# A change to a kernel

A Trainium2 kernel in raw Bass. Each change is traced through the code before it is run; then its result is given, and at the end why.

## The inputs

From the reference program:

~~~python
kernel_name = 'mk_rec_standalone_d1_rec_r8_6c65bb'
~~~

The reference program's inputs, by name, type and shape:

~~~text
r_dense_x: float32 [512, 13]
r_cat_idx: int32 [512, 26]
L0_rec_emb_table: float32 [26, 12500, 128]
L0_rec_Wd1: float32 [13, 512]
L0_rec_bd1: float32 [512]
L0_rec_Wd2: float32 [512, 256]
L0_rec_bd2: float32 [256]
L0_rec_Wdf: float32 [256, 128]
L0_rec_bdf: float32 [128]
L0_rec_Wt1: float32 [479, 1024]
L0_rec_bt1: float32 [1024]
L0_rec_Wt2: float32 [1024, 1024]
L0_rec_bt2: float32 [1024]
L0_rec_Wt3: float32 [1024, 512]
L0_rec_bt3: float32 [512]
L0_rec_Wt4: float32 [512, 256]
L0_rec_bt4: float32 [256]
L0_rec_Wo: float32 [256, 1]
L0_rec_bo: float32 [1]
~~~

## The kernel

This version passes the check below. Lines that stand in the diff are not repeated here, as marked.

~~~python
import concourse.bass as bass
from concourse import mybir
from contextlib import ExitStack
F32 = mybir.dt.float32
F32R = mybir.dt.float32r
I32 = mybir.dt.int32
U32 = mybir.dt.uint32
ALU = mybir.AluOpType
ACT = mybir.ActivationFunctionType
P = 128
N_CAT, N_CONT, E, VOCAB = 26, 13, 128, 12500
BATCH = 512
TILES = BATCH // P
BOT = [N_CONT, 512, 256, E]
NZ = N_CAT + 1
HALF = NZ // 2
PAIRS = NZ * HALF
PAIR_CHUNKS = 3
IC = NZ // PAIR_CHUNKS
PC = IC * HALF
TOP = [PAIRS + E, 1024, 1024, 512, 256]
M1, M2, M3 = (n // P for n in TOP[1:4])
# ... lines 23 to 31 stand in the diff
ACT_ZT, DVE_ZT = 5, 3
# ... lines 33 to 45 stand in the diff
for _name, _n in (("bd1", 4), ("bd2", 2), ("bdf", 1), ("bt1", M1), ("bo", 1)):
    COLS[_name] = _at
    _at += _n
N_SMALL = _at
ROW2, ROW3, ROW4, ROWO = 0, TOP[2], TOP[2] + TOP[3], TOP[2] + TOP[3] + TOP[4]
N_ROWS = ROWO + TOP[4]
def at_least(engine, sem, n):
    if n > 0:
        engine.wait_ge(sem, n)
def build(nc, x_t, cat_idx, emb, small, rows_in, wd1, wd2, wdf, wt1, wt2, wt3, wt4, out):
    ctx = ExitStack()
    with ctx:
        def sb(name, shape, dt=F32, where=ctx):
            return where.enter_context(nc.sbuf_tensor(name, shape, dt))
        def pb(name, shape, dt=F32):
            return ctx.enter_context(nc.psum_tensor(name, shape, dt))
        def sem(name):
            return ctx.enter_context(nc.semaphore(name))
        w1 = sb("w1", [P, PAIR_CHUNKS, TOP[1]])
        w2h = sb("w2h", [P, M1, TOP[2]], F32R)
        w3h = sb("w3h", [P, M2, TOP[3]], F32R)
        with ExitStack() as whole:
            w2 = sb("w2", [P, M1, TOP[2]], where=whole)
            w3 = sb("w3", [P, M2, TOP[3]], where=whole)
        w2l = sb("w2l", [P, M1, TOP[2]], F32R)
        w3l = sb("w3l", [P, M2, TOP[3]], F32R)
        w4 = sb("w4", [P, M3, TOP[4]])
        sm = sb("sm", [P, N_SMALL])
# ... lines 74 to 80 stand in the diff
        pre = sb("pre", [P, TILES, M1, P])
        ident = sb("ident", [P, P])
        row_of = sb("row_of", [P, TILES, N_CAT], I32)
# ... lines 84 to 104 stand in the diff
        a2l = sb("a2l", [P, M2, P], F32R)
        xc = act[:, 0, :][0:N_CONT, :]
        wd1_sb = a3[:].rearrange("p a b -> p (a b)")[0:N_CONT, :]
        flat_pre = pre[:].rearrange("p t m b -> p (t m b)")
        h1 = flat_pre[:, 0:4 * BATCH].rearrange("p (m b) -> p m b", m=4)
        h2 = flat_pre[:, 4 * BATCH:6 * BATCH].rearrange("p (m b) -> p m b", m=2)
        tp = pb("tp", [P, 2, 512])
        gp = pb("gp", [P, 4, 512])
        mp = pb("mp", [P, 2, 512])
        idx_in = sem("idx_in")
        bottom_in = sem("bottom_in")
        small_in = sem("small_in")
        wd2_in = sem("wd2_in")
        w1d_in = sem("w1d_in")
        w1_in = [sem(f"w1_in{c}") for c in range(PAIR_CHUNKS)]
        w4_in = sem("w4_in")
        rows_sem = sem("rows_sem")
        w_in = [sem(f"w_in{n}") for n in range(SPLIT_LOADS)]
        base_made = sem("base_made")
        ident_made = sem("ident_made")
        zeroed = sem("zeroed")
        idx_step = sem("idx_step")
        gathered = [[sem(f"gathered{p}_{g}") for g in range(NG)] for p in range(2)]
        bot_ready = sem("bot_ready")
        bot_out = sem("bot_out")
        pre_ready = sem("pre_ready")
        pre_out = sem("pre_out")
        w_hi = sem("w_hi")
        w_lo = sem("w_lo")
        ft_ready = sem("ft_ready")
# ... lines 135 to 142 stand in the diff
        pairs_ready = sem("pairs_ready")
        xt_ready = sem("xt_ready")
        l1_ready = sem("l1_ready")
        l1_out = sem("l1_out")
        a1_hi = sem("a1_hi")
        a1_lo = sem("a1_lo")
        l2_ready = sem("l2_ready")
        a2_hi = sem("a2_hi")
        a2_lo = sem("a2_lo")
        l3_ready = sem("l3_ready")
        raw_ready = sem("raw_ready")
        turned = sem("turned")
        a3_ready = sem("a3_ready")
# ... lines 156 to 176 stand in the diff
            return zt[:, :, :, f0:f0 + nf].rearrange(order)
# ... lines 178 to 186 stand in the diff
            k = 2 * (n - M1)
            return [w[:, k:k + 2, :].rearrange("p k n -> p (k n)") for w in (w3, w3h, w3l)]
        block = ctx.enter_context(nc.Block())
        @block.sync
        def _(sp):
            sp.dma_start(idx[:], cat_idx.rearrange("(t p) c -> p t c", p=P)).then_inc(idx_in, 16)
            sp.dma_start(wd1_sb[:], wd1).then_inc(bottom_in, 16)
            sp.dma_start(xc[:], x_t).then_inc(bottom_in, 16)
            sp.dma_start(sm[:], small).then_inc(small_in, 16)
            sp.dma_start(wd2_sb[:], wd2.rearrange("(k p) n -> p k n", p=P)).then_inc(wd2_in, 16)
            sp.wait_ge(idx_step, 4)
            sp.dma_start(wdf_sb[:], wdf.rearrange("(k p) n -> p k n", p=P)).then_inc(wd2_in, 16)
            def load_to_split(n):
                dst = split_weights(n)[0]
                if n < M1:
                    src = wt2[n * P:(n + 1) * P, :]
                else:
                    k = 2 * (n - M1)
                    src = wt3[k * P:(k + 2) * P, :].rearrange("(k p) n -> p k n", p=P)
                    dst = dst.rearrange("p (k n) -> p k n", k=2)
                sp.dma_start(dst, src).then_inc(w_in[n], 16)
            load_to_split(0)
            sp.dma_start(w1d[:], wt1[PAIRS:PAIRS + E, :]).then_inc(w1d_in, 16)
            for n in range(1, M1):
                if n >= 3:
                    sp.wait_ge(w_in[n - 2], 16)
                load_to_split(n)
            for c in range(PAIR_CHUNKS):
                if c < 2:
                    sp.wait_ge(w_in[M1 - 2 + c], 16)
                else:
                    sp.wait_ge(w1_in[0], 16)
                sp.dma_start(w1[0:PC, c, :], wt1[c * PC:(c + 1) * PC, :]).then_inc(w1_in[c], 16)
            for n in range(M1, SPLIT_LOADS):
                sp.wait_ge(w1_in[2] if n < M1 + 2 else w_in[n - 2], 16)
# ... lines 222 to 231 stand in the diff
            pool.memset(ident[:], 0.0).then_inc(ident_made, 1)
            pool.wait_ge(ident_made, 1)
            pool.affine_select(out=ident[:], in_=ident[:], compare_op=ALU.not_equal, fill=1.0, base=0,
                               pattern=[[-1, P]], channel_multiplier=1).then_inc(ident_made, 1)
            pool.wait_ge(idx_step, 4)
            for t in range(TILES):
                for f in range(N_CAT):
                    n = N_CAT * t + f
                    if n >= RING:
                        before, was = divmod(n - RING, N_CAT)
                        pool.wait_ge(ft_ready, NG * before + was // ZG + 1)
                    pool.indirect_dma_start(
                        out=rows[:, n % RING, :], out_offset=None, in_=emb.rearrange("c v e -> (c v) e"),
                        in_offset=bass.IndirectOffsetOnAxis(ap=row_of[:, t, f:f + 1].bitcast(U32), axis=0),
                    ).then_inc(gathered[t % 2][f // ZG], 16)
        @block.tensor
        def _(pe):
            def bottom():
                pe.wait_ge(bottom_in, 32)
                n = 0
                for m in range(4):
                    at_least(pe, bot_out, n - 1)
                    pe.matmul(mp[:, n % 2, :], wd1_sb[:, m * P:(m + 1) * P], xc[:], start=True, stop=True).then_inc(bot_ready, 1)
                    n += 1
                pe.wait_ge(wd2_in, 32)
                for m in range(2):
                    at_least(pe, bot_out, n - 1)
                    for k in range(4):
                        if m == 0:
                            pe.wait_ge(bot_out, k + 1)
                        last = pe.matmul(mp[:, n % 2, :], wd2_sb[:, k, m * P:(m + 1) * P], h1[:, k, :], start=(k == 0), stop=(k == 3))
                    last.then_inc(bot_ready, 1)
                    n += 1
                for k in range(2):
                    pe.wait_ge(bot_out, 4 + k + 1)
                    last = pe.matmul(mp[:, n % 2, :], wdf_sb[:, k, :], h2[:, k, :], start=(k == 0), stop=(k == 1))
                last.then_inc(bot_ready, 1)
            def dense_products(m):
                if m == 0:
                    pe.wait_ge(bot_out, 7)
                elif m >= 2:
                    pe.wait_ge(pre_out, m - 1)
                pe.matmul(mp[:, (m + 1) % 2, :], w1d[:, m * P:(m + 1) * P], dense_t[:], start=True, stop=True).then_inc(pre_ready, 1)
# ... lines 275 to 313 stand in the diff
                    for g in FEATURES_1[t].get(m, ()):
                        transpose_features(t + 1, g)
                    if m == 0:
                        pe.wait_ge(xt_ready, t + 1)
                    for k in range(PAIR_CHUNKS):
                        last = pe.matmul(tp[:, m // 4, (m % 4) * P:(m % 4 + 1) * P], w1[0:PC, k, m * P:(m + 1) * P], xt[0:PC, k, :],
# ... lines 320 to 329 stand in the diff
                    pe.wait_ge(w_lo, M1)
                at_least(pe, z4_ready, t)
                for n in range(PRODUCTS_2):
                    for g in FEATURES_2[t].get(n, ()):
                        transpose_features(t + 1, g)
                    if n == TURN_2:
                        turn(t, 0)
                    h, k, part = n // (3 * M1), n % (3 * M1) // 3, n % 3
                    cols = slice(h * HALF2, (h + 1) * HALF2)
                    if h == 0 and k % 4 == 0 and part == 0:
                        pe.wait_ge(a1_hi, 2 * t + k // 4 + 1)
                    if h == 0 and k % 4 == 0 and part == 2:
                        pe.wait_ge(a1_lo, 2 * t + k // 4 + 1)
                    a, w = ((a1h, w2h), (a1h, w2l), (a1l, w2h))[part]
                    last = pe.matmul(mp[:, h, :], a[:, k, :], w[:, k, cols], start=(k == 0 and part == 0), stop=(k == M1 - 1 and part == 2))
                    if k == M1 - 1 and part == 2:
                        last.then_inc(l2_ready, 1)
# ... lines 347 to 357 stand in the diff
                        pe.wait_ge(a2_hi, 2 * t + k // 4 + 1)
                    if k % 4 == 0 and part == 2:
# ... lines 360 to 370 stand in the diff
                for k in range(M3):
                    if t < TILES - 1 and k == 0:
                        pe.wait_ge(a3_ready, t + 1)
                    if t == TILES - 1 and k % 2 == 0:
                        pe.wait_ge(a3_ready, t + 1 + k // 2)
                    last = pe.matmul(mp[:, 1, 0:TOP[4]], a3[:, k, :], w4[:, k, :], start=(k == 0), stop=(k == M3 - 1))
                last.then_inc(l4_ready, 1)
            bottom()
            pe.wait_ge(ident_made, 2)
            for g in range(2):
                transpose_features(0, g)
            pe.wait_ge(w1d_in, 16)
            for m in range(4):
                dense_products(m)
            transpose_features(0, 2)
            for m in range(4, M1):
# ... lines 387 to 394 stand in the diff
            pe.wait_ge(pre_out, M1)
# ... lines 396 to 409 stand in the diff
            layer_3(t)
            for h in range(2):
                pe.wait_ge(raw_ready, 3 * t + 2 + h + 1)
                for c in range(2):
# ... lines 414 to 419 stand in the diff
                weights, high, _ = split_weights(n)
                sc.wait_ge(w_in[n], 16)
                sc.copy(high, weights).then_inc(w_hi, 1)
            def bottom_out(n):
                name, m, dst = (("bd1", n, h1[:, n, :]) if n < 4 else ("bd2", n - 4, h2[:, n - 4, :]) if n < 6 else ("bdf", 0, dense_t[:]))
                sc.wait_ge(bot_ready, n + 1)
                sc.activation(dst, mp[:, n % 2, :], ACT.Relu, bias=bias(name, m)).then_inc(bot_out, 1)
            def dense_products_out(m):
                sc.wait_ge(pre_ready, m + 1)
                sc.activation(pre[:, :, m, :], mp[:, (m + 1) % 2, :].rearrange("p (t b) -> p t b", t=TILES), ACT.Identity,
                              bias=bias("bt1", m)).then_inc(pre_out, 1)
            def features(t, g):
                sc.wait_ge(ft_ready, NG * t + g + 1)
                sc.copy(zt_features(g), transposed(g)).then_inc(zt_act, 1)
                if g == 0:
                    if t == 0:
# ... lines 436 to 453 stand in the diff
            def layer_2_hi(t, h):
                sc.wait_ge(turned, 3 * t + h + 1)
# ... lines 456 to 465 stand in the diff
            for n in range(4):
                bottom_out(n)
            split_hi(0)
            split_hi(1)
            bottom_out(4)
            split_hi(2)
            split_hi(3)
            bottom_out(5)
            split_hi(4)
            bottom_out(6)
            sc.wait_ge(zeroed, 2)
            features(0, 0)
            for m in range(4):
                dense_products_out(m)
            features(0, 2)
            for m in range(4, M1):
                dense_products_out(m)
                if m % 2:
# ... lines 484 to 494 stand in the diff
            for t in range(TILES - 1):
                for m in range(M1):
# ... lines 497 to 534 stand in the diff
            ve.tensor_scalar(idx_clip[:], idx[:], float(-VOCAB), float(VOCAB - 1), ALU.max, ALU.min).then_inc(idx_step, 1)
            ve.wait_ge(idx_step, 1)
            ve.tensor_scalar(idx_neg[:], idx_clip[:], 0.0, float(VOCAB), ALU.is_lt, ALU.mult).then_inc(idx_step, 1)
            ve.wait_ge(idx_step, 2)
            ve.tensor_tensor(idx[:], idx_clip[:], idx_neg[:], ALU.add).then_inc(idx_step, 1)
# ... lines 540 to 547 stand in the diff
                ve.tensor_tensor(low, weights, high.bitcast(F32), ALU.subtract).then_inc(w_lo, 1)
# ... lines 549 to 566 stand in the diff
                ve.wait_ge(l1_ready, 2 * t + h + 1)
                ve.tensor_tensor(act[:, h, :], tp[:, h, :], pre[:, t, 4 * h:4 * h + 4, :].rearrange("p m b -> p (m b)"), ALU.add).then_inc(l1_out, 1)
            def layer_1_lo(t, h):
                ve.wait_ge(a1_hi, 2 * t + h + 1)
                ve.scalar_tensor_tensor(out=a1l[:, 4 * h:4 * h + 4, :].rearrange("p m b -> p (m b)"), in0=act[:, h, :], scalar=0.0,
                                        in1=a1h[:, 4 * h:4 * h + 4, :].rearrange("p m b -> p (m b)").bitcast(F32),
                                        op0=ALU.max, op1=ALU.subtract).then_inc(a1_lo, 1)
            def layer_2_sum(t, h):
                ve.wait_ge(l2_ready, 2 * t + h + 1)
                ve.tensor_tensor(raw[:, h, :], mp[:, h, :], bc[:, ROW2 + h * HALF2:ROW2 + (h + 1) * HALF2], ALU.add).then_inc(raw_ready, 1)
            def layer_2_lo(t, h):
                ve.wait_ge(a2_hi, 2 * t + h + 1)
                ve.scalar_tensor_tensor(out=a2l[:, 4 * h:4 * h + 4, :].rearrange("p m b -> p (m b)"), in0=tp[:, h, :], scalar=0.0,
                                        in1=a2h[:, 4 * h:4 * h + 4, :].rearrange("p m b -> p (m b)").bitcast(F32),
                                        op0=ALU.max, op1=ALU.subtract).then_inc(a2_lo, 1)
            def layer_3_sum(t):
                ve.wait_ge(l3_ready, t + 1)
                ve.tensor_tensor(raw[:, 0, :], mp[:, 0, :], bc[:, ROW3:ROW3 + TOP[3]], ALU.add).then_inc(raw_ready, 1)
            def last_layers(t):
                ve.wait_ge(l4_ready, t + 1)
                ve.tensor_tensor(z4[:, 0, :], mp[:, 1, 0:TOP[4]], bc[:, ROW4:ROW4 + TOP[4]], ALU.add).then_inc(z4_ready, 1)
                ve.wait_ge(z4_ready, t + 1)
                ve.scalar_tensor_tensor(out=z4[:, 1, :], in0=z4[:, 0, :], scalar=0.0, in1=bc[:, ROWO:ROWO + TOP[4]], op0=ALU.max,
                                        op1=ALU.mult, accum_out=logits[:, t:t + 1]).then_inc(logits_ready, 1)
            for n in range(5):
                split_lo(n)
            features(0, 1)
            for n in range(5, 7):
# ... lines 595 to 605 stand in the diff
            ve.wait_ge(rows_sem, 16)
            for t in range(TILES - 1):
                for m in range(M1):
# ... lines 609 to 618 stand in the diff
                    if n == PRODUCTS_2 // 2:
                        layer_2_sum(t, 0)
                    for g in FEATURES_2[t].get(n, ()):
                        if g % 2:
                            features(t + 1, g)
                    if n == TURN_2:
                        layer_2_lo(t, 0)
                layer_2_sum(t, 1)
                for n in range(PRODUCTS_3):
# ... lines 628 to 645 stand in the diff
            ve.wait_ge(l3_ready, t + 1)
            for h in range(2):
                ve.tensor_tensor(raw[:, 0, 2 * h * P:2 * (h + 1) * P], mp[:, 0, 2 * h * P:2 * (h + 1) * P],
                                 bc[:, ROW3 + 2 * h * P:ROW3 + 2 * (h + 1) * P], ALU.add).then_inc(raw_ready, 1)
            last_layers(t)
def pair_rows():
    rows = []
    for i in range(NZ):
        for d in range(1, HALF + 1):
            lo, hi = sorted((i, (i + d) % NZ))
            rows.append(lo * (2 * NZ - lo - 1) // 2 + hi - lo - 1)
    return rows
def kernel(**inputs):
    import numpy as np
    import concourse.bacc as bacc
    from concourse.bass_utils import run_bass_kernel_spmd as run
    a = {k.replace("L0_rec_", ""): np.asarray(v) for k, v in inputs.items()}
    small = np.concatenate([np.broadcast_to(a[n], (P, 1)) if n == "bo" else a[n].reshape(-1, P).T for n in COLS], axis=1)
    order = pair_rows() + list(range(PAIRS, PAIRS + E))
    laid_out = {
        "x_t": a["r_dense_x"].T, "cat_idx": a["r_cat_idx"], "emb": a["emb_table"], "small": small,
# ... lines 667 to 673 stand in the diff
        arrays[f"in_{name}"] = x
        args.append(nc.dram_tensor(f"in_{name}", x.shape, mybir.dt.from_np(x.dtype), kind="ExternalInput").ap())
    args.append(nc.dram_tensor("out_0", (BATCH, 1), F32, kind="ExternalOutput").ap())
    build(nc, *args)
    r = run(nc, [arrays], core_ids=[0])
    return r.results[0]["out_0"]
~~~

## The check

Each version is built for the chip and then run in the instruction-level simulator with its race detector on. The run must end, and the outputs must be finite and agree with the reference within bounds. A version can fail by a data race, a semaphore race, a deadlock, NaN or inf, wrong values, a read of memory that it has not written, or a refusal by the build. The simulator fills memory that was never written with NaN and refuses most reads of bytes that still belong to an earlier tile.

## Change 1, to the kernel above

~~~diff
--- before.py
+++ after.py
@@ -23,9 +23,7 @@
 HALF2 = TOP[2] // 2
 Q = 4
 GROUPS = P // Q
-ROUNDS = 4
-ROUND = GROUPS // ROUNDS
-BANK = ROUND // 2
+SQ = 32
 ZG = 4
 Z_GROUPS = [(f, min(ZG, N_CAT - f)) for f in range(0, N_CAT, ZG)]
 NG = len(Z_GROUPS)
@@ -33,13 +31,14 @@
 RING = 38
 PRODUCTS_2, PRODUCTS_3 = 6 * M1, 3 * M2
 FEATURES_1 = [{1: [0], 3: [1], 6: [2]}, {0: [0], 1: [1], 4: [2]}, {0: [0], 1: [1], 3: [2], 7: [3]}, {}]
-FEATURES_2 = [{10: [3], 32: [4]}, {4: [3], 26: [4], 46: [5]}, {18: [4], 42: [5]}, {}]
-FEATURES_3 = [{4: [5], 16: [6]}, {10: [6]}, {2: [6]}, {}]
-GRAM_FROM = [PRODUCTS_3, 18, 9, PRODUCTS_3]
-TURN_AFTER = 6
-SUMS_3 = [0, 0, 1, 0]
-RELU_3 = [0, 0, 2, 0]
+FEATURES_2 = [{10: [3], 32: [4]}, {4: [3], 20: [4], 40: [5]}, {18: [4], 40: [5]}, {}]
+FEATURES_3 = [{2: [5], 16: [6]}, {2: [6]}, {0: [6]}, {}]
+GRAMS_AT = [PRODUCTS_3, 6, 6, PRODUCTS_3]
+PAIRS_AT = PRODUCTS_3 - 3
+GROUPS_BEFORE_TURN = 8
+TURN_3_AT, LAYER_4_AT = 1, 4
 TURN_2 = PRODUCTS_2 // 2 + 6
+TURN_2B = 6
 SPLIT_LOADS = M1 + M2 // 2
 COLS = {}
 _at = 0
@@ -74,7 +73,8 @@
         bc = sb("bc", [P, N_ROWS])
         rows = sb("rows", [P, RING, E])
         zt = sb("zt", [P, GROUPS, Q, 32])
-        s_ij = sb("s_ij", [P, NZ, GROUPS])
+        xb = sb("xb", [P, NZ + HALF, SQ])
+        xp = sb("xp", [P, NZ, HALF])
         raw = sb("raw", [P, 2, HALF2])
         xt = sb("xt", [P, PAIR_CHUNKS, P])
         dense_t = sb("dense_t", [P, BATCH])
@@ -84,21 +84,17 @@
         act = sb("act", [P, 2, HALF2])
         a3 = sb("a3", [P, M3, P])
         z4 = sb("z4", [P, 2, TOP[4]])
-        logits = sb("logits", [P, TILES])
-        probs = sb("probs", [P, TILES])
+        logits = sb("logits", [P, P])
+        probs = sb("probs", [TILES, P])
         table_warm = sb("table_warm", [P, 1])
         with ExitStack() as start:
-            xb = sb("xb", [P, NZ + HALF, 32], where=start)
-            with ExitStack() as first:
-                wdf_sb = sb("wdf_sb", [P, 2, BOT[3]], where=first)
-                idx = sb("idx", [P, TILES, N_CAT], I32, where=first)
-                idx_clip = sb("idx_clip", [P, TILES, N_CAT], I32, where=first)
-                idx_neg = sb("idx_neg", [P, TILES, N_CAT], I32, where=first)
-                base = sb("base", [P, TILES, N_CAT], I32, where=first)
-            xp = sb("xp", [P, NZ, HALF], where=start)
-            sb("gap", [P, 2 * M1 * P - 32 * (NZ + HALF) - PAIRS], where=start)
             w1d = sb("w1d", [P, TOP[1]], where=start)
             wd2_sb = sb("wd2_sb", [P, 4, BOT[2]], where=start)
+            wdf_sb = sb("wdf_sb", [P, 2, BOT[3]], where=start)
+            idx = sb("idx", [P, TILES, N_CAT], I32, where=start)
+            idx_clip = sb("idx_clip", [P, TILES, N_CAT], I32, where=start)
+            idx_neg = sb("idx_neg", [P, TILES, N_CAT], I32, where=start)
+            base = sb("base", [P, TILES, N_CAT], I32, where=start)
         a1h = sb("a1h", [P, M1, P], F32R)
         a1l = sb("a1l", [P, M1, P], F32R)
         a2h = sb("a2h", [P, M2, P], F32R)
@@ -135,8 +131,6 @@
         zt_act = sem("zt_act")
         zt_dve = sem("zt_dve")
         gram_ready = sem("gram_ready")
-        ex_act = sem("ex_act")
-        ex_dve = sem("ex_dve")
         xb_ready = sem("xb_ready")
         xp_act = sem("xp_act")
         xp_dve = sem("xp_dve")
@@ -156,21 +150,16 @@
         l4_ready = sem("l4_ready")
         z4_ready = sem("z4_ready")
         logits_ready = sem("logits_ready")
+        logits_turned = sem("logits_turned")
         probs_ready = sem("probs_ready")
         out_done = sem("out_done")
         def bias(name, m):
             return sm[:, COLS[name] + m:COLS[name] + m + 1]
-        def gram_banks(r):
-            return gp[:, 2 * (r % 2):2 * (r % 2) + 2, :]
-        def blocks(r, q):
-            n = BANK * Q * NZ
-            pairs = gram_banks(r)[32 * q:32 * q + NZ, :, 0:n].rearrange("p k (g c) -> p k g c", g=BANK)
-            return pairs[:, :, :, NZ * q:NZ * (q + 1)]
-        def sums(r, q):
-            return s_ij[32 * q:32 * q + NZ, :, ROUND * r:ROUND * (r + 1)].rearrange("p j (k g) -> p k g j", k=2)
+        def grams_by_column(n):
+            return gp[:, 0:2, :].rearrange("p k (g j) -> p j (k g)", j=SQ)[:, 0:n, :]
         def pairs_of(i0, n):
             flat = xb[:].rearrange("p a b -> p (a b)")
-            return bass.AP(tensor=flat.tensor, offset=flat.offset + 33 * i0 + 32, ap=[list(flat.ap[0]), [33, n], [32, HALF]])
+            return bass.AP(tensor=flat.tensor, offset=flat.offset + (SQ + 1) * i0 + SQ, ap=[list(flat.ap[0]), [SQ + 1, n], [SQ, HALF]])
         def zt_features(g):
             f0, nf = Z_GROUPS[g]
             order = "p g q f -> p q g f" if g % 2 == 0 else "p g q f -> p f q g"
@@ -178,9 +167,13 @@
         def transposed(g):
             nf = Z_GROUPS[g][1]
             order = "p (f q g) -> p q g f" if g % 2 == 0 else "p (f q g) -> p f q g"
-            return gp[:, g % 4, 0:nf * P].rearrange(order, f=nf, q=Q)
+            return gp[:, 2 + g % 2, 0:nf * P].rearrange(order, f=nf, q=Q)
         def turned_bank(t, h):
-            return gp[:, 0, :] if t == TILES - 1 and h == 3 else tp[:, h % 2, :]
+            if h < 2:
+                return tp[:, h, :]
+            if t == TILES - 1:
+                return tp[:, 0, :] if h == 2 else gp[:, 0, :]
+            return tp[:, 0, :] if t == 0 else gp[:, 0, :]
         def split_weights(n):
             if n < M1:
                 return [w[:, n, :] for w in (w2, w2h, w2l)]
@@ -222,10 +215,9 @@
                 load_to_split(n)
             sp.dma_start(w4[:], wt4.rearrange("(k p) n -> p k n", p=P)).then_inc(w4_in, 16)
             sp.dma_start(bc[:], bass.AP(tensor=rows_in.tensor, offset=rows_in.offset, ap=[[0, P], [1, N_ROWS]])).then_inc(rows_sem, 16)
-            for t in range(TILES):
-                sp.wait_ge(probs_ready, t + 1)
-                sp.dma_start(out[t * P:(t + 1) * P, :], probs[:, t:t + 1]).then_inc(out_done, 16)
-            sp.wait_ge(out_done, 16 * TILES)
+            sp.wait_ge(probs_ready, 1)
+            sp.dma_start(out.rearrange("(t p) c -> t (p c)", p=P), probs[:]).then_inc(out_done, 16)
+            sp.wait_ge(out_done, 16)
         @block.gpsimd
         def _(pool):
             pool.iota(base[:], pattern=[[0, TILES], [VOCAB, N_CAT]], base=0, channel_multiplier=0).then_inc(base_made, 1)
@@ -275,39 +267,38 @@
             def transpose_features(t, g):
                 f0, nf = Z_GROUPS[g]
                 pe.wait_ge(gathered[t % 2][g], 16 * nf * (t // 2 + 1))
-                if g == 0:
-                    at_least(pe, ex_act, ROUNDS * t)
-                    at_least(pe, ex_dve, ROUNDS * t)
+                if g == 2:
+                    pe.wait_ge(zt_act, ACT_ZT * t + 1)
+                elif g == 3:
+                    pe.wait_ge(zt_dve, DVE_ZT * t + 1)
                 elif g == 4:
-                    pe.wait_ge(zt_act, ACT_ZT * t + 1)
+                    pe.wait_ge(zt_act, ACT_ZT * t + 3)
                 elif g == 5:
-                    pe.wait_ge(zt_dve, DVE_ZT * t + 1)
+                    pe.wait_ge(zt_dve, DVE_ZT * t + 2)
                 elif g == 6:
-                    pe.wait_ge(zt_act, ACT_ZT * t + 3)
+                    pe.wait_ge(zt_act, ACT_ZT * t + 4)
                 for n in range(nf):
-                    last = pe.transpose(gp[:, g % 4, n * P:(n + 1) * P], rows[:, (N_CAT * t + f0 + n) % RING, :], ident[:])
+                    last = pe.transpose(gp[:, 2 + g % 2, n * P:(n + 1) * P], rows[:, (N_CAT * t + f0 + n) % RING, :], ident[:])
                 last.then_inc(ft_ready, 1)
-            def gram(t, g):
-                r, k = divmod(g, ROUND)
-                if g == 0:
+            def grams(t, g0, g1):
+                if g0 == 0:
                     pe.wait_ge(zt_act, ACT_ZT * (t + 1))
                     pe.wait_ge(zt_dve, DVE_ZT * (t + 1))
-                if k == 0 and r >= 2:
-                    pe.wait_ge(ex_act, ROUNDS * t + r - 1)
-                    pe.wait_ge(ex_dve, ROUNDS * t + r - 1)
-                n = Q * NZ
-                last = pe.matmul(gram_banks(r)[:, k // BANK, n * (k % BANK):n * (k % BANK + 1)],
-                                 zt[:, g, :, :].rearrange("p q f -> p (q f)"), zt[:, g, :, 0:NZ], start=True, stop=True)
-                if k == ROUND - 1:
+                for g in range(g0, g1):
+                    for q in range(Q):
+                        c = SQ * (g % 16)
+                        last = pe.matmul(gp[SQ * q:SQ * (q + 1), g // 16, c:c + NZ], zt[:, g, q, :], zt[:, g, q, 0:NZ], start=True, stop=True)
+                if g1 == GROUPS:
                     last.then_inc(gram_ready, 1)
             def transpose_pairs(t):
                 for c in range(PAIR_CHUNKS):
                     if c == 0:
                         pe.wait_ge(xp_act, t + 1)
+                        pe.wait_ge(xb_ready, 2 * (t + 1))
                     if c == 1:
                         pe.wait_ge(xp_dve, t + 1)
                     src = xp[:, IC * c:IC * (c + 1), :].rearrange("p i d -> p (i d)")
-                    last = pe.transpose(tp[0:PC, 1, c * P:(c + 1) * P], src, ident[:])
+                    last = pe.transpose(gp[0:PC, 1, c * P:(c + 1) * P], src, ident[:])
                 last.then_inc(pairs_ready, 1)
             def layer_1(t):
                 for m in range(M1):
@@ -320,10 +311,14 @@
                                          start=(k == 0), stop=(k == PAIR_CHUNKS - 1))
                     if m % 4 == 3:
                         last.then_inc(l1_ready, 1)
+                    if t >= 2 and m == TURN_3_AT:
+                        turn(t - 1, 2)
+                    if t >= 2 and m == LAYER_4_AT:
+                        layer_4(t - 1)
             def turn(t, h):
                 pe.wait_ge(raw_ready, 3 * t + h + 1)
                 for c in range(4):
-                    last = pe.transpose(tp[:, h % 2, c * P:(c + 1) * P], raw[:, h % 2, c * P:(c + 1) * P], ident[:])
+                    last = pe.transpose(turned_bank(t, h)[:, c * P:(c + 1) * P], raw[:, h % 2, c * P:(c + 1) * P], ident[:])
                 last.then_inc(turned, 1)
             def layer_2(t):
                 if t == 0:
@@ -347,11 +342,14 @@
             def layer_3(t):
                 if t == 0:
                     pe.wait_ge(w_lo, SPLIT_LOADS)
-                done = 0
                 for n in range(PRODUCTS_3):
                     for g in FEATURES_3[t].get(n, ()):
                         transpose_features(t + 1, g)
-                    if n == PRODUCTS_3 // 2:
+                    if n == GRAMS_AT[t]:
+                        grams(t + 1, 0, GROUPS)
+                    if n == PAIRS_AT and GRAMS_AT[t] < PRODUCTS_3:
+                        transpose_pairs(t + 1)
+                    if n == TURN_2B:
                         turn(t, 1)
                     k, part = n // 3, n % 3
                     if k % 4 == 0 and part == 0:
@@ -360,11 +358,7 @@
                         pe.wait_ge(a2_lo, 2 * t + k // 4 + 1)
                     a, w = ((a2h, w3h), (a2h, w3l), (a2l, w3h))[part]
                     last = pe.matmul(mp[:, 0, :], a[:, k, :], w[:, k, :], start=(n == 0), stop=(n == PRODUCTS_3 - 1))
-                    if n >= GRAM_FROM[t]:
-                        gram(t + 1, done)
-                        done += 1
                 last.then_inc(l3_ready, 1)
-                return done
             def layer_4(t):
                 if t == 0:
                     pe.wait_ge(w4_in, 16)
@@ -387,8 +381,7 @@
                 dense_products(m)
             for g in range(3, NG):
                 transpose_features(0, g)
-            for g in range(GROUPS):
-                gram(0, g)
+            grams(0, 0, GROUPS)
             transpose_pairs(0)
             for c in range(PAIR_CHUNKS):
                 pe.wait_ge(w1_in[c], 16)
@@ -396,14 +389,13 @@
             for t in range(TILES - 1):
                 layer_1(t)
                 layer_2(t)
-                done = layer_3(t)
-                for g in range(done, done + TURN_AFTER):
-                    gram(t + 1, g)
-                turn(t, 2)
-                for g in range(done + TURN_AFTER, GROUPS):
-                    gram(t + 1, g)
-                layer_4(t)
-                transpose_pairs(t + 1)
+                layer_3(t)
+                if t == 0:
+                    grams(1, 0, GROUPS_BEFORE_TURN)
+                    turn(0, 2)
+                    grams(1, GROUPS_BEFORE_TURN, GROUPS)
+                    layer_4(0)
+                    transpose_pairs(1)
             t = TILES - 1
             layer_1(t)
             layer_2(t)
@@ -414,6 +406,8 @@
                     last = pe.transpose(turned_bank(t, 2 + h)[:, c * P:(c + 1) * P], raw[:, 0, (2 * h + c) * P:(2 * h + c + 1) * P], ident[:])
                 last.then_inc(turned, 1)
             layer_4(t)
+            pe.wait_ge(logits_ready, TILES)
+            pe.transpose(mp[:, 0, 0:P], logits[:], ident[:]).then_inc(logits_turned, 1)
         @block.scalar
         def _(sc):
             def split_hi(n):
@@ -436,18 +430,11 @@
                         sc.wait_ge(bot_out, 7)
                     sc.copy(zt[:, :, :, N_CAT].rearrange("p g q -> p q g"),
                             dense_t[:, t * P:(t + 1) * P].rearrange("p (q g) -> p q g", q=Q)).then_inc(zt_act, 1)
-            def extract(t, r):
-                if r == 0:
-                    at_least(sc, xb_ready, 2 * t)
-                sc.wait_ge(gram_ready, ROUNDS * t + r + 1)
-                for q in range(2):
-                    last = sc.copy(sums(r, q), blocks(r, q))
-                last.then_inc(ex_act, 1)
             def pairs_out(t):
                 sc.wait_ge(xb_ready, 2 * t + 1)
                 sc.copy(xp[:, 0:NZ - HALF, :], pairs_of(0, NZ - HALF)).then_inc(xp_act, 1)
                 sc.wait_ge(pairs_ready, t + 1)
-                sc.copy(xt[0:PC, :, :].rearrange("p c b -> p (c b)"), tp[0:PC, 1, 0:PAIR_CHUNKS * P]).then_inc(xt_ready, 1)
+                sc.copy(xt[0:PC, :, :].rearrange("p c b -> p (c b)"), gp[0:PC, 1, 0:PAIR_CHUNKS * P]).then_inc(xt_ready, 1)
             def layer_1_hi(t, h):
                 sc.wait_ge(l1_out, 2 * t + h + 1)
                 sc.activation(a1h[:, 4 * h:4 * h + 4, :].rearrange("p m b -> p (m b)"), act[:, h, :], ACT.Relu).then_inc(a1_hi, 1)
@@ -456,10 +443,10 @@
                 sc.activation(a2h[:, 4 * h:4 * h + 4, :].rearrange("p m b -> p (m b)"), tp[:, h, :], ACT.Relu).then_inc(a2_hi, 1)
             def relu_3(t):
                 sc.wait_ge(turned, 3 * t + 3)
-                sc.activation(a3[:].rearrange("p m b -> p (m b)"), tp[:, 0, :], ACT.Relu).then_inc(a3_ready, 1)
-            def sigmoid(t):
-                sc.wait_ge(logits_ready, t + 1)
-                sc.activation(probs[:, t:t + 1], logits[:, t:t + 1], ACT.Sigmoid, bias=bias("bo", 0)).then_inc(probs_ready, 1)
+                sc.activation(a3[:].rearrange("p m b -> p (m b)"), turned_bank(t, 2), ACT.Relu).then_inc(a3_ready, 1)
+            def sigmoid():
+                sc.wait_ge(logits_turned, 1)
+                sc.activation(probs[:], mp[0:TILES, 0, 0:P], ACT.Sigmoid, bias=sm[0:TILES, COLS["bo"]:COLS["bo"] + 1]).then_inc(probs_ready, 1)
             sc.wait_ge(ident_made, 2)
             sc.activation(table_warm[:], ident[:, 0:1], ACT.Sigmoid)
             sc.wait_ge(small_in, 16)
@@ -484,11 +471,9 @@
                     split_hi(5 + m // 2 - 2)
             split_hi(7)
             features(0, 4)
+            features(0, 6)
             split_hi(M1)
             split_hi(M1 + 1)
-            features(0, 6)
-            for r in range(ROUNDS):
-                extract(0, r)
             pairs_out(0)
             split_hi(M1 + 2)
             split_hi(M1 + 3)
@@ -497,38 +482,36 @@
                     for g in FEATURES_1[t].get(m, ()):
                         if g % 2 == 0:
                             features(t + 1, g)
-                    if m == M1 - 2:
+                    if t >= 2 and m == TURN_3_AT + 1:
+                        relu_3(t - 1)
+                    if m == M1 - 3:
                         layer_1_hi(t, 0)
                 layer_1_hi(t, 1)
                 for n in range(PRODUCTS_2):
                     for g in FEATURES_2[t].get(n, ()):
                         if g % 2 == 0:
                             features(t + 1, g)
-                    if t >= 1 and n == 1:
-                        sigmoid(t - 1)
                     if n == TURN_2:
                         layer_2_hi(t, 0)
                 for n in range(PRODUCTS_3):
                     for g in FEATURES_3[t].get(n, ()):
                         if g % 2 == 0:
                             features(t + 1, g)
-                    if n == PRODUCTS_3 // 2:
+                    if n == TURN_2B:
                         layer_2_hi(t, 1)
-                for r in range(ROUNDS):
-                    if r == RELU_3[t]:
-                        relu_3(t)
-                    extract(t + 1, r)
+                if t == 0:
+                    relu_3(0)
                 pairs_out(t + 1)
             t = TILES - 1
+            relu_3(t - 1)
             layer_1_hi(t, 0)
             layer_1_hi(t, 1)
-            sigmoid(t - 1)
             layer_2_hi(t, 0)
             layer_2_hi(t, 1)
             for h in range(2):
                 sc.wait_ge(turned, 3 * t + 2 + h + 1)
                 sc.activation(a3[:, 2 * h:2 * h + 2, :].rearrange("p m b -> p (m b)"), turned_bank(t, 2 + h)[:, 0:2 * P], ACT.Relu).then_inc(a3_ready, 1)
-            sigmoid(t)
+            sigmoid()
         @block.vector
         def _(ve):
             ve.wait_ge(idx_in, 16)
@@ -540,8 +523,8 @@
             ve.wait_ge(idx_step, 3)
             ve.wait_ge(base_made, 1)
             ve.tensor_tensor(row_of[:], idx[:], base[:], ALU.add).then_inc(idx_step, 1)
-            ve.memset(s_ij[:], 0.0).then_inc(zeroed, 1)
-            ve.memset(zt[:, :, :, NZ:32], 0.0).then_inc(zeroed, 1)
+            ve.memset(zt[:, :, :, NZ:SQ], 0.0).then_inc(zeroed, 1)
+            ve.memset(logits[:], 0.0).then_inc(zeroed, 1)
             def split_lo(n):
                 weights, high, low = split_weights(n)
                 ve.wait_ge(w_hi, n + 1)
@@ -549,18 +532,10 @@
             def features(t, g):
                 ve.wait_ge(ft_ready, NG * t + g + 1)
                 ve.tensor_copy(zt_features(g), transposed(g)).then_inc(zt_dve, 1)
-            def extract(t, r):
-                if r == 0:
-                    at_least(ve, xb_ready, 2 * t)
-                ve.wait_ge(gram_ready, ROUNDS * t + r + 1)
-                for q in range(2, Q):
-                    last = ve.tensor_copy(sums(r, q), blocks(r, q))
-                last.then_inc(ex_dve, 1)
             def turn_sums(t):
-                ve.wait_ge(ex_act, ROUNDS * (t + 1))
-                ve.wait_ge(ex_dve, ROUNDS * (t + 1))
+                ve.wait_ge(gram_ready, t + 1)
                 for x, n in ((xb[:, 0:NZ, :], NZ), (xb[:, NZ:NZ + HALF, :], HALF)):
-                    ve.transpose(x.rearrange("p j i -> p (j i)"), s_ij[:, 0:n, :].rearrange("p j g -> p (j g)")).then_inc(xb_ready, 1)
+                    ve.transpose(x, grams_by_column(n)).then_inc(xb_ready, 1)
                 ve.wait_ge(xb_ready, 2 * (t + 1))
                 ve.tensor_copy(xp[:, NZ - HALF:NZ, :], pairs_of(NZ - HALF, HALF)).then_inc(xp_dve, 1)
             def layer_1_sum(t, h):
@@ -595,11 +570,9 @@
                 split_lo(n)
             features(0, 3)
             split_lo(7)
+            features(0, 5)
             split_lo(M1)
             split_lo(M1 + 1)
-            features(0, 5)
-            for r in range(ROUNDS):
-                extract(0, r)
             turn_sums(0)
             split_lo(M1 + 2)
             split_lo(M1 + 3)
@@ -609,10 +582,12 @@
                     for g in FEATURES_1[t].get(m, ()):
                         if g % 2:
                             features(t + 1, g)
-                    if m == M1 // 2 - 1:
+                    if m == M1 // 2:
                         layer_1_sum(t, 0)
                     if m == M1 - 2:
                         layer_1_lo(t, 0)
+                    if t >= 2 and m == M1 - 1:
+                        last_layers(t - 1)
                 layer_1_sum(t, 1)
                 layer_1_lo(t, 1)
                 for n in range(PRODUCTS_2):
@@ -628,18 +603,21 @@
                     for g in FEATURES_3[t].get(n, ()):
                         if g % 2:
                             features(t + 1, g)
-                    if n == PRODUCTS_3 // 2:
+                    if n == TURN_2B:
                         layer_2_lo(t, 1)
-                for r in range(ROUNDS):
-                    if r == SUMS_3[t]:
-                        layer_3_sum(t)
-                    extract(t + 1, r)
-                turn_sums(t + 1)
-                last_layers(t)
+                if t == 0:
+                    layer_3_sum(0)
+                    turn_sums(1)
+                    last_layers(0)
+                else:
+                    turn_sums(t + 1)
+                    layer_3_sum(t)
             t = TILES - 1
-            for h in range(2):
-                layer_1_sum(t, h)
-                layer_1_lo(t, h)
+            layer_1_sum(t, 0)
+            layer_1_lo(t, 0)
+            last_layers(t - 1)
+            layer_1_sum(t, 1)
+            layer_1_lo(t, 1)
             for h in range(2):
                 layer_2_sum(t, h)
                 layer_2_lo(t, h)
@@ -667,7 +645,7 @@
         "rows": np.concatenate([a[n].reshape(1, -1) for n in ("bt2", "bt3", "bt4", "Wo")], axis=1), "wd1": a["Wd1"], "wd2": a["Wd2"], "wdf": a["Wdf"],
         "wt1": a["Wt1"][order], "wt2": a["Wt2"], "wt3": a["Wt3"], "wt4": a["Wt4"],
     }
-    nc = bacc.Bacc("TRN2", target_bir_lowering=False, num_devices=1)
+    nc = bacc.Bacc("TRN2", target_bir_lowering=False, num_devices=1, dynamic_dma_scratch_size=8192)
     arrays, args = {}, []
     for name, x in laid_out.items():
         x = np.ascontiguousarray(x)
~~~

### Trace

1. The diff, in order.
 - Constants: `ROUNDS/ROUND/BANK` go, `SQ = 32` comes. `FEATURES_2/3`, `GRAMS_AT`, `PAIRS_AT = 21`, `GROUPS_BEFORE_TURN = 8`, `TURN_3_AT, LAYER_4_AT = 1, 4` and `TURN_2B = 6` set the schedule.
 - SBUF: `s_ij` goes; `xb` and `xp` become permanent; `logits` is [128,128], `probs` [4,128]; the `start` region is reordered.
 - Semaphores: `ex_act`, `ex_dve` go; `logits_turned` comes.
 - Views: `grams_by_column` on gp banks 0-1, `transposed` on banks 2-3, `turned_bank` by tile.
 - SP: one output DMA.
 - PE: new bank waits, `grams`, pairs into gp bank 1, the third turn and layer 4 of tiles 1 and 2 moved into the next `layer_1`, final logits transpose.
 - ACT and DVE: extracts removed, order changed, DVE transposes straight from PSUM.
 - Scratch: 8192 bytes.

2. SBUF space, bytes per partition. w1 12288, w2h 32768, w3h 16384, w2l+w3l 49152 (over the freed w2, w3), w4 4096, sm 64, bc 8192, rows 19456: 142400. zt 16384, xb 5120, xp 1404, raw 4096, xt 1536, dense_t 2048, pre 16384: 189372. ident 512, row_of 416, act 4096, a3 2048, z4 2048, logits 512, probs 512, table_warm 4: 199520. Four a buffers, 16384: 215904. The Trainium skill's SBUF page gives 224 KiB less a 16 KiB scratch, 212992, which this would exceed. With 8192 of scratch the limit is about 221,000, so it fits by about 5,100. PSUM is 2+4+2 = 8 banks.

3. Aliases in `start`. w1d (4096) lies under a1h, wd2_sb (4096) under a1l, and wdf_sb and the index buffers (2688) under a2h. The first a1h write waits `l1_out` 1, which follows PE `layer_1(0)`, after every dense product. a1l and a2h come later still. `row_of` is separate and permanent. Closed.

4. Feature banks. Even g uses bank 2 and ACT; odd g uses bank 3 and DVE. zt_act counts per tile: g0 1, dense column 2, g2 3, g4 4, g6 5. PE g=2 waits +1, g=4 +3, g=6 +4: each names the previous bank 2 reader. PE g=3 waits zt_dve +1 and g=5 +2: right too. Do g=0 and g=1 lack a guard now that the `ex_*` waits are gone? Tile t+1's group 0 follows `grams(t, 0, ...)`, which waited `ACT_ZT * (t + 1)` and `DVE_ZT * (t + 1)`. That closes bank reuse, and zt reuse as well, since `ft_ready` comes after those grams in PE order.

5. Gram contents. Output is `gp[32q:32q+32, g // 16, c:c+27]`, with c up to 480, ending at 507: inside a bank. The stationary operand has 32 columns, with 27 to 31 zeroed by `ve.memset(zt[:, :, :, NZ:SQ], 0.0)`, so all 32 partitions are written. ACT waits `zeroed` 2 before its first zt_act, and PE waits on zt_act. Columns 27 to 31 of each slot stay unwritten: are they read? `grams_by_column(n)` takes j below 27 or 13, so no. Each product is its own `start=True, stop=True`, so clearing bits harms no open sum. Column tiles at 0/32/64/96 are legal by the Trainium skill's TensorE page.

6. The DVE transpose. k has stride 512 and g stride 32 with count 16, so (k g) has a uniform stride 32 and count 32. The input is [128,27,32] in order j, sample; block j transposes to xb[32q+g, j, i], as `pairs_of` expects. Reading fp32 from two PSUM banks in one instruction is allowed. ACT's pairs 0 to 13 reach row 13+13 = 26, written by the first transpose, matching `2 * t + 1`. DVE's reach row 39, behind `2 * (t + 1)`. Whether the builder takes a three-dimensional operand here is not stated by the Trainium skill; the dimensions fit an ordinary pattern.

7. gp banks 0 and 1. Pairs write bank 1 only after `pe.wait_ge(xb_ready, 2 * (t + 1))`, so DVE has finished both reads. The next grams follow `layer_1(t)`, which waited `xt_ready, t + 1`, so ACT has left bank 1. xb and xp reuse: the next `gram_ready` follows `transpose_pairs(t)`, which waited xp_act and xp_dve. Turn(1,2) and turn(2,2) write bank 0 after that tile's grams were consumed, and `layer_4` waits a3_ready before `grams(3)`, or before the last turn into gp bank 0. No conflict.

8. First trip, t=0. FEATURES cover 0-2, 3-4, 5-6. After l3_ready, PE issues grams 0-7, then waits raw_ready 3; DVE runs `layer_3_sum(0)` before `turn_sums(1)`, so it arrives. PE ends the grams; ACT `relu_3(0)` waits turned 3; layer_4 follows; ACT `pairs_out(1)` gives xp_act 2. No cycle.

9. Middle trip, t=1. FEATURES give 0-2, 3-5, and 6 at n=2. At n=6 `grams(2)` waits 15 and 9: ACT reached n=2 before its `layer_2_hi` at 6, and DVE took g=5 at 40. Then turn(1,1); PE's a2_hi 4 wait is at n=12. At n=21 pairs wait on DVE `turn_sums(2)`, which precedes `layer_3_sum(1)`, so it does not wait for l3_ready 2. Could the order deadlock in layer_1(2)? Turn(1,2) waits raw_ready 6, supplied by that sum. ACT relu_3 at m=2 follows its g=0 copy at m=0. Layer 4 after m=4 waits a3_ready 2. DVE takes `last_layers(1)` at m=7. PE `layer_2(2)` waits z4_ready 2. It closes.

10. Accumulators and raw. mp bank 0 of layer_3(1) is read before z4_ready 2, which guards layer_2(2). mp bank 1 was read by `layer_2_sum(1,1)` before turn(1,1). raw[:,0] is rewritten only after l2_ready of tile 2, later than turn(1,2). tp bank 0 for tile 0's third turn was released by a2_lo, and a3_ready precedes layer_1(1).

11. Last tile. PE layer_1(3) holds turn(2,2) and layer_4(2). ACT does `relu_3(2)` first; DVE does sum and lo of half 0, then `last_layers(2)`, giving z4_ready 3 for layer_2(3). Final a3_ready counts are 4 and 5, as waited. GRAMS_AT[3] = 24 is never hit, and the pairs test fails on 24 < 24.

12. Output. Are the unused logits columns defined? The full memset is covered by `zeroed` 2, ordered through ACT, PE and gram_ready before the accumulator writes. PE waits logits_ready 4, by which time mp bank 0 is free. ACT reads [4,128] with a [4,1] bias present in all rows. The DMA target `t (p c)` matches. SP waits 16.

13. No fault found. The riskiest access is the DVE transpose straight from gp banks 0-1, ordered by `ve.wait_ge(gram_ready, t + 1)` and released by `xb_ready`; what remains is builder acceptance of its pattern and of the smaller scratch. The forecast is a pass.

Verdict before the run: it passes the check (chance of passing: 80 in 100).

### Result

The version passed the check. It also gave the right result on a Trainium2 chip.

## Why change 1 passed

A near version failed with a data race:

~~~text
PsumBankConflict: PSUM bank conflict (core 0): PE WRITE(gp) and the earlier DVE READ(gp) both use PSUM bank 3, partitions 0-31, and nothing orders them: the earlier instruction is DVE instruction #21 and engine PE is only synchronized with DVE instructions through #20.
Prior Instruction I-1928 : DVE StreamTranspose out=[dt.float32@xb_set+864:[[1280, 128], [1, 416]]] in=[dt.float32@gp_set:[[2048, 128], [1, 13], [32, 32]]]  update:S[xb_ready]++1
[cut]
~~~

From that version to this one:

~~~diff
--- before.py
+++ after.py
@@ -295,4 +295,5 @@
                     if c == 0:
                         pe.wait_ge(xp_act, t + 1)
+                        pe.wait_ge(xb_ready, 2 * (t + 1))
                     if c == 1:
                         pe.wait_ge(xp_dve, t + 1)
~~~

The tightest place is gp bank 1. The DVE transposes read both gram banks in two instructions, and PE then overwrites bank 1 with `pe.transpose(gp[0:PC, 1, c * P:(c + 1) * P], src, ident[:])`. The line that keeps this right is `pe.wait_ge(xb_ready, 2 * (t + 1))`.

The wait on `xp_act` alone is not enough. ACT's first pair copy starts after `sc.wait_ge(xb_ready, 2 * t + 1)`, so `xp_act` proves only that the first DVE transpose is done. `xp_dve` would cover the second, but PE waits for it only at `c == 1`, after the `c == 0` write.

The near version lacked exactly that wait. Its message names a DVE StreamTranspose with input `[1, 13], [32, 32]` and output at `xb_set+864`. The 13 columns are `HALF`, and 864 is 27 × 32, so this is the second transpose. PE was synchronized only through #20, which is likely the first transpose. PSUM bank 3 is gp bank 1, behind the two banks of `tp`. The message is cut before any PE instruction is shown; the `c == 0` pair transpose is likely.

The missing order comes from the code and the message. The Trainium skill's PSUM page gives the rule: two engines may not use one bank and quadrant at once, and the chip does not arbitrate.

The trace in hindsight. The forecast was right. Step 7 decided it: it quoted `pe.wait_ge(xb_ready, 2 * (t + 1))` and concluded that DVE had finished both reads before PE wrote gp bank 1. Step 6 supplied the split that makes the wait necessary, since ACT's copy needs only the first transpose. The recount gives the same 215904 bytes used, about 221,000 available and about 5,100 spare.



The result settles the two doubts left in steps 6 and 13: the build accepts the DVE transpose operand and the 8192-byte scratch. The correct result on the chip supports the transpose read across two PSUM banks. Step 13 named the right access and its release semaphore, though it did not say that `xp_act` alone would leave the second read open.

To carry over. When a change makes one engine read a PSUM bank in several instructions and another engine then reuses that bank, check that the wait before the first overwrite covers the last read, because a semaphore from a consumer of the first part does not.
